# A change to a kernel

A Trainium2 kernel in raw Bass. Each change is traced through the code before it is run; then its result is given, and at the end why.

## The inputs

From the reference program:

~~~python
kernel_name = 'mk_rec_standalone_d1_rec_r8_b08e5a'
~~~

The reference program's inputs, by name, type and shape:

~~~text
r_dense_inputs: float32 [2048, 13]
r_sparse_inputs: int32 [2048, 26]
L0_rec_tables: float32 [26, 12500, 32]
L0_rec_w_z: float32 [26, 32, 256]
L0_rec_w_p: float32 [26, 26, 256]
L0_rec_l_b: float32 [256]
L0_rec_W1: float32 [269, 128]
L0_rec_b1: float32 [128]
L0_rec_Wf: float32 [128, 1]
L0_rec_bf: float32 [1]
~~~

## The kernel

This version passes the check below.

~~~python
from contextlib import ExitStack
import concourse.bass as bass
from concourse import mybir
F32 = mybir.dt.float32
I32 = mybir.dt.int32
U32 = mybir.dt.uint32
ALU = mybir.AluOpType
ACT = mybir.ActivationFunctionType
AX = mybir.AxisListType
P = 128
Q = 32
BANK = 512
DMA = 16
UNITS = [(0, 4), (4, 8), (8, 12), (12, 16)] + [(f, f + 1) for f in range(16, 26)]
STAGES = [(0, 4), (4, 8), (8, 10), (10, 12), (12, 13), (13, 14)] + [(f, f + 1) for f in range(14, 26)]
PAIRS = 384
def pnn_kernel(nc, dense, sparse, tables, w_z, w_low, w_high, l_b, W1, b1, Wf, bf, out):
    BATCH, NF = sparse.shape
    ND = dense.shape[1]
    _, VOCAB, E = tables.shape
    NP, H = w_low.shape
    H1 = W1.shape[1]
    TILES = BATCH // P
    PER = P // E
    CH = (NF + PER - 1) // PER
    LAST = NF - PER * (CH - 1)
    HALVES = H // P
    QUADS = P // Q
    K = BANK // P
    ROUNDS = TILES // K
    FIRST_TILES = K
    BLOCKS = NP // P
    NU = len(UNITS)
    NS = len(STAGES)
    MOVES = [(0, 4), (4, 6), (6, CH)]
    NM = len(MOVES)
    PAIR_MOVES = [(0, BLOCKS - 1), (BLOCKS - 1, BLOCKS)]
    NPM = len(PAIR_MOVES)
    COPIES = 4
    PRODS = 3
    def pairs_before(g):
        return g * (g + 1) // 2
    def stage_pairs(s):
        first, end = STAGES[s]
        return pairs_before(end) - pairs_before(first)
    def chunk_fields(j):
        return LAST if j == CH - 1 else PER
    def chunk_rows(j):
        return E * chunk_fields(j)
    def unit_of(f):
        return next(u for u, (first, end) in enumerate(UNITS) if first <= f < end)
    def move_of(j):
        return next(m for m, (first, end) in enumerate(MOVES) if first <= j < end)
    def pair_move_of(c):
        return next(m for m, (first, end) in enumerate(PAIR_MOVES) if first <= c < end)
    def stage_of(f):
        return next(s for s, (first, end) in enumerate(STAGES) if first <= f < end)
    NPAIRS = pairs_before(NF)
    MOST = max(stage_pairs(s) for s in range(NS))
    assert E == Q and PER == QUADS and BATCH % (P * K) == 0 and ND <= Q and H1 == P
    assert NPAIRS <= NP == PAIRS and NP % P == 0 and UNITS[-1][1] == STAGES[-1][1] == NF
    table_rows = tables.rearrange("f v e -> (f v) e")
    with ExitStack() as ctx:
        def sb(name, shape, dt=F32):
            return ctx.enter_context(nc.sbuf_tensor(name, shape, dt))
        def ps(name, shape):
            return ctx.enter_context(nc.psum_tensor(name, shape, F32))
        def sem(name):
            return ctx.enter_context(nc.semaphore(name))
        raw = sb("raw", [P, TILES, NF], I32)
        wrap = sb("wrap", [P, TILES, NF])
        bounded = sb("bounded", [P, TILES, NF])
        field_start = sb("field_start", [P, NF], I32)
        which = sb("which", [P, TILES, NF], U32)
        ident = sb("ident", [P, P])
        dense_in = sb("dense_in", [P, TILES, Q])
        dense_T = sb("dense_T", [ND, TILES, P])
        wz = sb("wz", [P, CH, H])
        w_pair = sb("w_pair", [P, BLOCKS, H])
        w_back = sb("w_back", [P, BLOCKS, H])
        w1 = sb("w1", [P, HALVES, H1])
        w1_dense = sb("w1_dense", [ND, H1])
        wf = sb("wf", [H1, 1])
        lb_col = sb("lb_col", [P, HALVES])
        b1_col = sb("b1_col", [H1, 1])
        bf_one = sb("bf_one", [1, 1])
        rows = sb("rows", [P, 2, NF, K, E])
        rows_T = sb("rows_T", [P, CH, PER, K, Q])
        field_rows = sb("field_rows", [P, CH, K, P])
        prod = sb("prod", [P, PRODS, K * MOST * E])
        pairs = sb("pairs", [P, K, NP])
        pairs_T = sb("pairs_T", [P, BLOCKS, K, QUADS, Q])
        pair_rows = sb("pair_rows", [P, BLOCKS, K, P])
        hidden0 = sb("hidden0", [P, HALVES, BANK])
        hidden1 = sb("hidden1", [H1, BANK])
        scores = sb("scores", [1, BATCH])
        ps_copy = ps("ps_copy", [P, COPIES, PER, K, E])
        ps_h0 = ps("ps_h0", [P, HALVES, BANK])
        ps_h1 = ps("ps_h1", [P, BANK])
        ps_end = ps("ps_end", [P, BANK])
        raw_in = sem("raw_in")
        rest_in = sem("rest_in")
        dense_loaded = sem("dense_loaded")
        wz_in = sem("wz_in")
        w_pair_in = sem("w_pair_in")
        mlp_in = sem("mlp_in")
        start_made = sem("start_made")
        ident_zero = sem("ident_zero")
        ident_made = sem("ident_made")
        wrap_made = sem("wrap_made")
        bounded_made = sem("bounded_made")
        which_made = sem("which_made")
        dense_zeroed = sem("dense_zeroed")
        pairs_zeroed = sem("pairs_zeroed")
        w_pair_made = sem("w_pair_made")
        dense_turned = sem("dense_turned")
        dense_made = sem("dense_made")
        landed = [[sem(f"landed_{r}_{u}") for u in range(NU)] for r in range(ROUNDS)]
        copied = sem("copied")
        multiplied = sem("multiplied")
        summed = sem("summed")
        rows_turned = sem("rows_turned")
        rows_laid = sem("rows_laid")
        pairs_turned = sem("pairs_turned")
        pairs_laid = sem("pairs_laid")
        lz_summed = sem("lz_summed")
        lp_summed = sem("lp_summed")
        hidden0_made = sem("hidden0_made")
        h1_summed = sem("h1_summed")
        hidden1_made = sem("hidden1_made")
        logit_made = sem("logit_made")
        scored = sem("scored")
        stored = sem("stored")
        MLP_LOADS = 6
        BLOCK_END = [next(g for g in range(NF) if pairs_before(g + 1) >= min(P * (c + 1), NPAIRS)) for c in range(BLOCKS)]
        block = ctx.enter_context(nc.Block())
        @block.sync
        def _(sp):
            indices = sparse.rearrange("(p t) f -> p t f", t=TILES)
            sp.dma_start(raw[:, 0:FIRST_TILES, :], indices[:, 0:FIRST_TILES, :]).then_inc(raw_in, DMA)
            sp.dma_start(raw[:, FIRST_TILES:, :], indices[:, FIRST_TILES:, :]).then_inc(rest_in, DMA)
            sp.wait_ge(dense_zeroed, 1)
            sp.dma_start(dense_in[:, :, 0:ND], dense.rearrange("(p t) d -> p t d", t=TILES)).then_inc(dense_loaded, DMA)
            wz_rows = w_z.rearrange("f e h -> (f e) h")
            sp.dma_start(wz[:, 0:CH - 1, :], wz_rows[0:(CH - 1) * P, :].rearrange("(j p) h -> p j h", p=P))\
                .then_inc(wz_in, DMA)
            sp.dma_start(wz[0:LAST * E, CH - 1, :], wz_rows[(CH - 1) * P:, :]).then_inc(wz_in, DMA)
            sp.dma_start(w_pair[:, :, :], w_low.rearrange("(c p) h -> p c h", p=P)).then_inc(w_pair_in, DMA)
            sp.dma_start(w_back[:, :, :], w_high.rearrange("(c p) h -> p c h", p=P)).then_inc(w_pair_in, DMA)
            sp.dma_start(w1[:, :, :], W1[0:H, :].rearrange("(c p) n -> p c n", p=P)).then_inc(mlp_in, DMA)
            sp.dma_start(w1_dense[:, :], W1[H:H + ND, :]).then_inc(mlp_in, DMA)
            sp.dma_start(wf[:, :], Wf[:, :]).then_inc(mlp_in, DMA)
            with nc.allow_non_contiguous_dma(reason="bias columns, a few hundred values"):
                sp.dma_start(lb_col[:, :], l_b.rearrange("(c p) -> p c", p=P)).then_inc(mlp_in, DMA)
                sp.dma_start(b1_col[:, :], b1.rearrange("(p o) -> p o", o=1)).then_inc(mlp_in, DMA)
            sp.dma_start(bf_one[:, :], bf.rearrange("(p o) -> p o", o=1)).then_inc(mlp_in, DMA)
            sp.wait_ge(scored, ROUNDS)
            sp.dma_start(out.rearrange("b o -> o b"), scores[:, :]).then_inc(stored, DMA)
            sp.wait_ge(stored, DMA)
        @block.gpsimd
        def _(pool):
            nc.gpsimd.iota(field_start[:, :], pattern=[[VOCAB, NF]], base=0, channel_multiplier=0)\
                .then_inc(start_made, 1)
            nc.gpsimd.memset(ident[:, :], 0.0).then_inc(ident_zero, 1)
            pool.wait_ge(ident_zero, 1)
            nc.gpsimd.affine_select(out=ident[:, :], in_=ident[:, :], compare_op=ALU.not_equal, fill=1.0, base=0,
                                    pattern=[[-1, P]], channel_multiplier=1).then_inc(ident_made, 1)
            for r in range(ROUNDS):
                if r == 0:
                    pool.wait_ge(which_made, 1)
                if r == 1:
                    pool.wait_ge(which_made, 2)
                if r >= 2:
                    pool.wait_ge(multiplied, NS * (r - 1))
                    pool.wait_ge(rows_turned, CH * (r - 1))
                for f in range(NF):
                    for k in range(K):
                        t = K * r + k
                        nc.gpsimd.indirect_dma_start(
                            rows[:, r % 2, f, k, :], None, table_rows,
                            bass.IndirectOffsetOnAxis(ap=which[:, t, f:f + 1], axis=0),
                        ).then_inc(landed[r][unit_of(f)], DMA)
        @block.vector
        def _(dve):
            def indices(n, first, end):
                part = (slice(None), slice(first, end), slice(None))
                nc.vector.tensor_scalar(wrap[part], raw[part], 0.0, float(VOCAB), ALU.is_lt, ALU.mult)\
                    .then_inc(wrap_made, 1)
                dve.wait_ge(wrap_made, n)
                nc.vector.scalar_tensor_tensor(out=bounded[part], in0=raw[part], scalar=float(VOCAB - 1),
                                               in1=wrap[part], op0=ALU.min, op1=ALU.add).then_inc(bounded_made, 1)
                dve.wait_ge(bounded_made, n)
                starts = field_start[:, :].rearrange("p (o f) -> p o f", o=1).broadcast_to([P, end - first, NF])
                nc.vector.scalar_tensor_tensor(out=which[part], in0=bounded[part], scalar=0.0, in1=starts,
                                               op0=ALU.max, op1=ALU.add).then_inc(which_made, 1)
            def products(n, s):
                first, end = STAGES[s]
                return prod[:, n % PRODS, 0:K * stage_pairs(s) * E].rearrange("p (k n e) -> p k n e", k=K, e=E)
            def multiply(r, s):
                n = NS * r + s
                first, end = STAGES[s]
                dve.wait_ge(copied, NU * r + unit_of(end - 1) + 1)
                if n >= PRODS:
                    dve.wait_ge(summed, n - PRODS + 1)
                for g in range(first, end):
                    u = unit_of(g)
                    own = ps_copy[:, (NU * r + u) % COPIES, g - UNITS[u][0], :, :].rearrange("p k (o e) -> p k o e", o=1)
                    at = pairs_before(g) - pairs_before(first)
                    ins = nc.vector.tensor_tensor(products(n, s)[:, :, at:at + g + 1, :],
                                                  own.broadcast_to([P, K, g + 1, E]),
                                                  rows[:, r % 2, 0:g + 1, :, :].rearrange("p f k e -> p k f e"), ALU.mult)
                ins.then_inc(multiplied, 1)
            def add_up(r, s):
                n = NS * r + s
                first, end = (pairs_before(g) for g in STAGES[s])
                dve.wait_ge(multiplied, n + 1)
                if r and s == 0:
                    dve.wait_ge(pairs_turned, BLOCKS * r)
                nc.vector.tensor_reduce(pairs[:, :, first:end], products(n, s), AX.X, ALU.add).then_inc(summed, 1)
            def turn_rows(r, j):
                n = chunk_fields(j)
                for u in range(unit_of(PER * j), unit_of(PER * j + n - 1) + 1):
                    first, end = UNITS[u]
                    dve.wait_ge(landed[r][u], DMA * K * (end - first))
                if r:
                    dve.wait_ge(rows_laid, NM * (r - 1) + move_of(j) + 1)
                nc.vector.transpose(rows_T[:, j, 0:n, :, :].rearrange("p f k b -> p (f k b)"),
                                    rows[:, r % 2, PER * j:PER * j + n, :, :].rearrange("p f k e -> p (f k e)"))\
                    .then_inc(rows_turned, 1)
            def turn_pairs(r, c):
                dve.wait_ge(summed, NS * r + stage_of(BLOCK_END[c]) + 1)
                if r:
                    dve.wait_ge(pairs_laid, NPM * (r - 1) + pair_move_of(c) + 1)
                nc.vector.transpose(pairs_T[:, c, :, :, :].rearrange("p k c b -> p k (c b)"),
                                    pairs[:, :, P * c:P * (c + 1)]).then_inc(pairs_turned, 1)
            dve.wait_ge(raw_in, DMA)
            dve.wait_ge(start_made, 1)
            indices(1, 0, FIRST_TILES)
            nc.vector.memset(dense_in[:, :, :], 0.0).then_inc(dense_zeroed, 1)
            dve.wait_ge(rest_in, DMA)
            indices(2, FIRST_TILES, TILES)
            nc.vector.memset(pairs[:, :, NPAIRS:NP], 0.0).then_inc(pairs_zeroed, 1)
            dve.wait_ge(pairs_zeroed, 1)
            dve.wait_ge(dense_turned, 1)
            for u in range(QUADS):
                ins = nc.vector.tensor_scalar(dense_T[:, u:TILES:QUADS, :],
                                              ps_end[Q * u:Q * u + ND, :].rearrange("d (g b) -> d g b", b=P),
                                              0.0, None, ALU.max)
            ins.then_inc(dense_made, 1)
            dve.wait_ge(w_pair_in, 2 * DMA)
            nc.vector.tensor_tensor(w_pair[:, :, :], w_pair[:, :, :], w_back[:, :, :], ALU.add).then_inc(w_pair_made, 1)
            for r in range(ROUNDS):
                for s in range(NS + 1):
                    if s < NS:
                        for j in range(CH):
                            if s == stage_of(UNITS[unit_of(PER * j + chunk_fields(j) - 1)][0]):
                                turn_rows(r, j)
                        multiply(r, s)
                    if s:
                        add_up(r, s - 1)
                        for c in range(BLOCKS):
                            if stage_of(BLOCK_END[c]) == s - 1:
                                turn_pairs(r, c)
        @block.scalar
        def _(act):
            def copy_fields(r, u):
                first, end = UNITS[u]
                n = NU * r + u - COPIES
                if n >= 0:
                    act.wait_ge(multiplied, NS * (n // NU) + stage_of(UNITS[n % NU][1] - 1) + 1)
                act.wait_ge(landed[r][u], DMA * K * (end - first))
                nc.scalar.copy(ps_copy[:, (NU * r + u) % COPIES, 0:end - first, :, :],
                               rows[:, r % 2, first:end, :, :]).then_inc(copied, 1)
            def lay_rows(r, m, q):
                first, end = MOVES[m]
                if q == 0:
                    act.wait_ge(rows_turned, CH * r + end)
                    if r:
                        act.wait_ge(lz_summed, CH * (r - 1) + end)
                for u in range(PER):
                    n = sum(u < chunk_fields(j) for j in range(first, end))
                    if n:
                        ins = nc.scalar.copy(field_rows[Q * u:Q * (u + 1), first:first + n, :, Q * q:Q * (q + 1)],
                                             rows_T[Q * q:Q * (q + 1), first:first + n, u, :, :])
                if q == QUADS - 1:
                    ins.then_inc(rows_laid, 1)
            def lay_pairs(r, m):
                first, end = PAIR_MOVES[m]
                act.wait_ge(pairs_turned, BLOCKS * r + end)
                if r:
                    act.wait_ge(lp_summed, BLOCKS * (r - 1) + end)
                for u in range(QUADS):
                    for q in range(QUADS):
                        ins = nc.scalar.copy(pair_rows[Q * u:Q * (u + 1), first:end, :, Q * q:Q * (q + 1)],
                                             pairs_T[Q * q:Q * (q + 1), first:end, :, u, :])
                ins.then_inc(pairs_laid, 1)
            def make_hidden0(r):
                if r == 0:
                    act.wait_ge(mlp_in, DMA * MLP_LOADS)
                else:
                    act.wait_ge(h1_summed, r)
                act.wait_ge(lp_summed, BLOCKS * (r + 1))
                for h in range(HALVES):
                    nc.scalar.activation(hidden0[:, h, :], ps_h0[:, h, :], ACT.Relu, bias=lb_col[:, h:h + 1])\
                        .then_inc(hidden0_made, 1)
            def make_hidden1(r):
                act.wait_ge(h1_summed, r + 1)
                if r:
                    act.wait_ge(logit_made, r)
                nc.scalar.activation(hidden1[:, :], ps_h1[:, :], ACT.Relu, bias=b1_col[:, 0:1])\
                    .then_inc(hidden1_made, 1)
            def make_scores(r):
                act.wait_ge(logit_made, r + 1)
                places = scores[:, :].rearrange("o (b t) -> o t b", t=TILES)[:, K * r:K * (r + 1), :]
                nc.scalar.activation(places, ps_end[0:1, :].rearrange("o (t b) -> o t b", b=P), ACT.Sigmoid,
                                     bias=bf_one[:, 0:1]).then_inc(scored, 1)
            for r in range(ROUNDS):
                for u, (first, end) in enumerate(UNITS):
                    copy_fields(r, u)
                    if r and first == 0:
                        lay_pairs(r - 1, 1)
                    if r and first == 8:
                        make_hidden0(r - 1)
                    if 15 <= end - 1 < 19:
                        lay_rows(r, 0, end - 16)
                    if r and first == 17:
                        make_hidden1(r - 1)
                    if r and first == 20:
                        make_scores(r - 1)
                    if first == 23:
                        lay_rows(r, 1, 0)
                        lay_rows(r, 1, 1)
                    if first == 24:
                        lay_rows(r, 1, 2)
                        lay_rows(r, 1, 3)
                lay_pairs(r, 0)
                for q in range(QUADS):
                    lay_rows(r, 2, q)
            lay_pairs(ROUNDS - 1, 1)
            make_hidden0(ROUNDS - 1)
            make_hidden1(ROUNDS - 1)
            make_scores(ROUNDS - 1)
        @block.tensor
        def _(pe):
            pe.wait_ge(ident_made, 1)
            pe.wait_ge(dense_loaded, DMA)
            for g in range(TILES // QUADS):
                ins = nc.tensor.transpose(ps_end[:, g * P:(g + 1) * P],
                                          dense_in[:, QUADS * g:QUADS * (g + 1), :].rearrange("p t d -> p (t d)"),
                                          ident[:, :])
            ins.then_inc(dense_turned, 1)
            pe.wait_ge(dense_made, 1)
            def sum_lz(r, j):
                if r == 0 and j == 0:
                    pe.wait_ge(wz_in, DMA * 2)
                if r and j == 0:
                    pe.wait_ge(hidden0_made, HALVES * r)
                pe.wait_ge(rows_laid, NM * r + move_of(j) + 1)
                n = chunk_rows(j)
                for h in range(HALVES):
                    ins = nc.tensor.matmul(ps_h0[:, h, :], wz[0:n, j, h * P:(h + 1) * P],
                                           field_rows[0:n, j, :, :].rearrange("p t b -> p (t b)"),
                                           start=(j == 0), stop=False)
                ins.then_inc(lz_summed, 1)
            def sum_lp(r, c):
                if r == 0 and c == 0:
                    pe.wait_ge(w_pair_made, 1)
                pe.wait_ge(pairs_laid, NPM * r + pair_move_of(c) + 1)
                for h in range(HALVES):
                    ins = nc.tensor.matmul(ps_h0[:, h, :], w_pair[:, c, h * P:(h + 1) * P],
                                           pair_rows[:, c, :, :].rearrange("p t b -> p (t b)"),
                                           start=False, stop=(c == BLOCKS - 1))
                ins.then_inc(lp_summed, 1)
            def sum_h1(r):
                if r == 0:
                    pe.wait_ge(mlp_in, DMA * MLP_LOADS)
                else:
                    pe.wait_ge(hidden1_made, r)
                nc.tensor.matmul(ps_h1[:, :], w1_dense[:, :],
                                 dense_T[:, K * r:K * (r + 1), :].rearrange("d t b -> d (t b)"), start=True, stop=False)
                for h in range(HALVES):
                    pe.wait_ge(hidden0_made, HALVES * r + h + 1)
                    ins = nc.tensor.matmul(ps_h1[:, :], w1[:, h, :], hidden0[:, h, :], start=False, stop=(h == HALVES - 1))
                ins.then_inc(h1_summed, 1)
            def sum_logit(r):
                pe.wait_ge(hidden1_made, r + 1)
                if r:
                    pe.wait_ge(scored, r)
                nc.tensor.matmul(ps_end[0:1, :], wf[:, :], hidden1[:, :], start=True, stop=True).then_inc(logit_made, 1)
            for r in range(ROUNDS):
                for j in range(MOVES[1][1]):
                    sum_lz(r, j)
                for c in range(*PAIR_MOVES[0]):
                    sum_lp(r, c)
                for j in range(*MOVES[2]):
                    sum_lz(r, j)
                for c in range(*PAIR_MOVES[1]):
                    sum_lp(r, c)
                sum_h1(r)
                sum_logit(r)
_INS = ['r_dense_inputs', 'r_sparse_inputs', 'L0_rec_tables', 'L0_rec_w_z', 'w_low', 'w_high', 'L0_rec_l_b',
        'L0_rec_W1', 'L0_rec_b1', 'L0_rec_Wf', 'L0_rec_bf']
def kernel(**inputs):
    import numpy as _np
    import concourse.bacc as _bacc
    from concourse import mybir as _mybir
    from concourse.bass_utils import run_bass_kernel_spmd as _run
    w_p = _np.asarray(inputs['L0_rec_w_p'])
    places = [(f, g) for g in range(w_p.shape[0]) for f in range(g + 1)]
    w_low = _np.zeros((PAIRS, w_p.shape[2]), w_p.dtype)
    w_high = _np.zeros_like(w_low)
    for i, (f, g) in enumerate(places):
        w_low[i] = w_p[f, g]
        if f < g:
            w_high[i] = w_p[g, f]
    laid = dict(inputs, w_low=w_low, w_high=w_high)
    nc = _bacc.Bacc("TRN2", target_bir_lowering=False, num_devices=1)
    arrays, args = {}, []
    for name in _INS:
        a = _np.ascontiguousarray(laid[name])
        arrays[f"in_{name}"] = a
        args.append(nc.dram_tensor(f"in_{name}", a.shape, _mybir.dt.from_np(a.dtype), kind="ExternalInput").ap())
    batch = inputs['r_dense_inputs'].shape[0]
    args.append(nc.dram_tensor("out_0", (batch, 1), _mybir.dt.float32, kind="ExternalOutput").ap())
    pnn_kernel(nc, *args)
    r = _run(nc, [arrays], core_ids=[0])
    return r.results[0]["out_0"]
~~~

## The check

Each version is built for the chip and then run in the instruction-level simulator with its race detector on. The run must end, and the outputs must be finite and agree with the reference within bounds. A version can fail by a data race, a semaphore race, a deadlock, NaN or inf, wrong values, a read of memory that it has not written, or a refusal by the build. The simulator fills memory that was never written with NaN and refuses most reads of bytes that still belong to an earlier tile. The race detector takes semaphore waits and drains, with what follows from them, as order. Queue order serves between TensorE's matmuls and transposes, except in the row-tile case below; on another engine it does not order a compute instruction's write after an earlier compute instruction's read, whatever the distance. It also counts as data races, when nothing orders them, two engines on one PSUM bank and 32-partition quadrant, reads included; two matmuls from different row tiles of one tiling mode into one bank and quadrant; and two Pool instructions in which different Q7 cores both read or both write the same 16 partitions, the cores being counted from each operand's start partition. A wait on an engine's compute instruction covers its earlier compute instructions. Most reads of SBUF or PSUM bytes last written under another tensor's name are refused, padding included.

## Change 1, to the kernel above

~~~diff
--- before.py
+++ after.py
@@ -32,10 +32,12 @@
     BLOCKS = NP // P
     NU = len(UNITS)
     NS = len(STAGES)
-    MOVES = [(0, 4), (4, 6), (6, CH)]
+    MOVES = [(0, 4), (4, CH - 1)]
     NM = len(MOVES)
-    PAIR_MOVES = [(0, BLOCKS - 1), (BLOCKS - 1, BLOCKS)]
-    NPM = len(PAIR_MOVES)
+    MOVED = CH - 1
+    TURNS = BLOCKS + 1
+    ROW_TURN = BLOCKS - 1
+    PAIR_TURN = [c if c < BLOCKS - 1 else BLOCKS for c in range(BLOCKS)]
     COPIES = 4
     PRODS = 3
     def pairs_before(g):
@@ -51,8 +53,6 @@
         return next(u for u, (first, end) in enumerate(UNITS) if first <= f < end)
     def move_of(j):
         return next(m for m, (first, end) in enumerate(MOVES) if first <= j < end)
-    def pair_move_of(c):
-        return next(m for m, (first, end) in enumerate(PAIR_MOVES) if first <= c < end)
     def stage_of(f):
         return next(s for s, (first, end) in enumerate(STAGES) if first <= f < end)
     NPAIRS = pairs_before(NF)
@@ -84,20 +84,19 @@
         lb_col = sb("lb_col", [P, HALVES])
         b1_col = sb("b1_col", [H1, 1])
         bf_one = sb("bf_one", [1, 1])
-        rows = sb("rows", [P, 2, NF, K, E])
-        rows_T = sb("rows_T", [P, CH, PER, K, Q])
+        rows = sb("rows", [P, 2, K, NF, E])
+        rows_T = sb("rows_T", [P, MOVED, K, PER, Q])
         field_rows = sb("field_rows", [P, CH, K, P])
         prod = sb("prod", [P, PRODS, K * MOST * E])
         pairs = sb("pairs", [P, K, NP])
-        pairs_T = sb("pairs_T", [P, BLOCKS, K, QUADS, Q])
         pair_rows = sb("pair_rows", [P, BLOCKS, K, P])
         hidden0 = sb("hidden0", [P, HALVES, BANK])
         hidden1 = sb("hidden1", [H1, BANK])
         scores = sb("scores", [1, BATCH])
-        ps_copy = ps("ps_copy", [P, COPIES, PER, K, E])
+        ps_copy = ps("ps_copy", [P, COPIES, K, PER, E])
         ps_h0 = ps("ps_h0", [P, HALVES, BANK])
         ps_h1 = ps("ps_h1", [P, BANK])
-        ps_end = ps("ps_end", [P, BANK])
+        ps_turn = ps("ps_turn", [P, BANK])
         raw_in = sem("raw_in")
         rest_in = sem("rest_in")
         dense_loaded = sem("dense_loaded")
@@ -121,8 +120,8 @@
         summed = sem("summed")
         rows_turned = sem("rows_turned")
         rows_laid = sem("rows_laid")
-        pairs_turned = sem("pairs_turned")
-        pairs_laid = sem("pairs_laid")
+        turned = sem("turned")
+        evicted = sem("evicted")
         lz_summed = sem("lz_summed")
         lp_summed = sem("lp_summed")
         hidden0_made = sem("hidden0_made")
@@ -172,12 +171,13 @@
                     pool.wait_ge(which_made, 2)
                 if r >= 2:
                     pool.wait_ge(multiplied, NS * (r - 1))
-                    pool.wait_ge(rows_turned, CH * (r - 1))
+                    pool.wait_ge(rows_turned, MOVED * (r - 1))
+                    pool.wait_ge(turned, TURNS * (r - 2) + ROW_TURN + 1)
                 for f in range(NF):
                     for k in range(K):
                         t = K * r + k
                         nc.gpsimd.indirect_dma_start(
-                            rows[:, r % 2, f, k, :], None, table_rows,
+                            rows[:, r % 2, k, f, :], None, table_rows,
                             bass.IndirectOffsetOnAxis(ap=which[:, t, f:f + 1], axis=0),
                         ).then_inc(landed[r][unit_of(f)], DMA)
         @block.vector
@@ -204,18 +204,18 @@
                     dve.wait_ge(summed, n - PRODS + 1)
                 for g in range(first, end):
                     u = unit_of(g)
-                    own = ps_copy[:, (NU * r + u) % COPIES, g - UNITS[u][0], :, :].rearrange("p k (o e) -> p k o e", o=1)
+                    own = ps_copy[:, (NU * r + u) % COPIES, :, g - UNITS[u][0], :].rearrange("p k (o e) -> p k o e", o=1)
                     at = pairs_before(g) - pairs_before(first)
                     ins = nc.vector.tensor_tensor(products(n, s)[:, :, at:at + g + 1, :],
                                                   own.broadcast_to([P, K, g + 1, E]),
-                                                  rows[:, r % 2, 0:g + 1, :, :].rearrange("p f k e -> p k f e"), ALU.mult)
+                                                  rows[:, r % 2, :, 0:g + 1, :], ALU.mult)
                 ins.then_inc(multiplied, 1)
             def add_up(r, s):
                 n = NS * r + s
                 first, end = (pairs_before(g) for g in STAGES[s])
                 dve.wait_ge(multiplied, n + 1)
                 if r and s == 0:
-                    dve.wait_ge(pairs_turned, BLOCKS * r)
+                    dve.wait_ge(turned, TURNS * r)
                 nc.vector.tensor_reduce(pairs[:, :, first:end], products(n, s), AX.X, ALU.add).then_inc(summed, 1)
             def turn_rows(r, j):
                 n = chunk_fields(j)
@@ -224,15 +224,9 @@
                     dve.wait_ge(landed[r][u], DMA * K * (end - first))
                 if r:
                     dve.wait_ge(rows_laid, NM * (r - 1) + move_of(j) + 1)
-                nc.vector.transpose(rows_T[:, j, 0:n, :, :].rearrange("p f k b -> p (f k b)"),
-                                    rows[:, r % 2, PER * j:PER * j + n, :, :].rearrange("p f k e -> p (f k e)"))\
+                nc.vector.transpose(rows_T[:, j, :, 0:n, :].rearrange("p k f b -> p k (f b)"),
+                                    rows[:, r % 2, :, PER * j:PER * j + n, :].rearrange("p k f e -> p k (f e)"))\
                     .then_inc(rows_turned, 1)
-            def turn_pairs(r, c):
-                dve.wait_ge(summed, NS * r + stage_of(BLOCK_END[c]) + 1)
-                if r:
-                    dve.wait_ge(pairs_laid, NPM * (r - 1) + pair_move_of(c) + 1)
-                nc.vector.transpose(pairs_T[:, c, :, :, :].rearrange("p k c b -> p k (c b)"),
-                                    pairs[:, :, P * c:P * (c + 1)]).then_inc(pairs_turned, 1)
             dve.wait_ge(raw_in, DMA)
             dve.wait_ge(start_made, 1)
             indices(1, 0, FIRST_TILES)
@@ -244,7 +238,7 @@
             dve.wait_ge(dense_turned, 1)
             for u in range(QUADS):
                 ins = nc.vector.tensor_scalar(dense_T[:, u:TILES:QUADS, :],
-                                              ps_end[Q * u:Q * u + ND, :].rearrange("d (g b) -> d g b", b=P),
+                                              ps_turn[Q * u:Q * u + ND, :].rearrange("d (g b) -> d g b", b=P),
                                               0.0, None, ALU.max)
             ins.then_inc(dense_made, 1)
             dve.wait_ge(w_pair_in, 2 * DMA)
@@ -252,15 +246,12 @@
             for r in range(ROUNDS):
                 for s in range(NS + 1):
                     if s < NS:
-                        for j in range(CH):
+                        for j in range(MOVED):
                             if s == stage_of(UNITS[unit_of(PER * j + chunk_fields(j) - 1)][0]):
                                 turn_rows(r, j)
                         multiply(r, s)
                     if s:
                         add_up(r, s - 1)
-                        for c in range(BLOCKS):
-                            if stage_of(BLOCK_END[c]) == s - 1:
-                                turn_pairs(r, c)
         @block.scalar
         def _(act):
             def copy_fields(r, u):
@@ -269,31 +260,35 @@
                 if n >= 0:
                     act.wait_ge(multiplied, NS * (n // NU) + stage_of(UNITS[n % NU][1] - 1) + 1)
                 act.wait_ge(landed[r][u], DMA * K * (end - first))
-                nc.scalar.copy(ps_copy[:, (NU * r + u) % COPIES, 0:end - first, :, :],
-                               rows[:, r % 2, first:end, :, :]).then_inc(copied, 1)
+                nc.scalar.copy(ps_copy[:, (NU * r + u) % COPIES, :, 0:end - first, :],
+                               rows[:, r % 2, :, first:end, :]).then_inc(copied, 1)
             def lay_rows(r, m, q):
                 first, end = MOVES[m]
                 if q == 0:
-                    act.wait_ge(rows_turned, CH * r + end)
+                    act.wait_ge(rows_turned, MOVED * r + end)
                     if r:
                         act.wait_ge(lz_summed, CH * (r - 1) + end)
                 for u in range(PER):
                     n = sum(u < chunk_fields(j) for j in range(first, end))
                     if n:
                         ins = nc.scalar.copy(field_rows[Q * u:Q * (u + 1), first:first + n, :, Q * q:Q * (q + 1)],
-                                             rows_T[Q * q:Q * (q + 1), first:first + n, u, :, :])
+                                             rows_T[Q * q:Q * (q + 1), first:first + n, :, u, :])
                 if q == QUADS - 1:
                     ins.then_inc(rows_laid, 1)
-            def lay_pairs(r, m):
-                first, end = PAIR_MOVES[m]
-                act.wait_ge(pairs_turned, BLOCKS * r + end)
-                if r:
-                    act.wait_ge(lp_summed, BLOCKS * (r - 1) + end)
-                for u in range(QUADS):
-                    for q in range(QUADS):
-                        ins = nc.scalar.copy(pair_rows[Q * u:Q * (u + 1), first:end, :, Q * q:Q * (q + 1)],
-                                             pairs_T[Q * q:Q * (q + 1), first:end, :, u, :])
-                ins.then_inc(pairs_laid, 1)
+            def evict(r, i):
+                act.wait_ge(turned, TURNS * r + i + 1)
+                if i == ROW_TURN:
+                    n = chunk_rows(CH - 1)
+                    if r:
+                        act.wait_ge(lz_summed, CH * r)
+                    nc.scalar.copy(field_rows[0:n, CH - 1, :, :].rearrange("p k b -> p (k b)"), ps_turn[0:n, :])\
+                        .then_inc(evicted, 1)
+                else:
+                    c = PAIR_TURN.index(i)
+                    if r:
+                        act.wait_ge(lp_summed, BLOCKS * (r - 1) + c + 1)
+                    nc.scalar.copy(pair_rows[:, c, :, :].rearrange("p k b -> p (k b)"), ps_turn[:, :])\
+                        .then_inc(evicted, 1)
             def make_hidden0(r):
                 if r == 0:
                     act.wait_ge(mlp_in, DMA * MLP_LOADS)
@@ -312,19 +307,22 @@
             def make_scores(r):
                 act.wait_ge(logit_made, r + 1)
                 places = scores[:, :].rearrange("o (b t) -> o t b", t=TILES)[:, K * r:K * (r + 1), :]
-                nc.scalar.activation(places, ps_end[0:1, :].rearrange("o (t b) -> o t b", b=P), ACT.Sigmoid,
+                nc.scalar.activation(places, ps_h1[0:1, :].rearrange("o (t b) -> o t b", b=P), ACT.Sigmoid,
                                      bias=bf_one[:, 0:1]).then_inc(scored, 1)
             for r in range(ROUNDS):
                 for u, (first, end) in enumerate(UNITS):
                     copy_fields(r, u)
                     if r and first == 0:
-                        lay_pairs(r - 1, 1)
+                        evict(r - 1, ROW_TURN)
+                        evict(r - 1, PAIR_TURN[-1])
                     if r and first == 8:
                         make_hidden0(r - 1)
                     if 15 <= end - 1 < 19:
                         lay_rows(r, 0, end - 16)
                     if r and first == 17:
                         make_hidden1(r - 1)
+                    if first == 19:
+                        evict(r, PAIR_TURN[0])
                     if r and first == 20:
                         make_scores(r - 1)
                     if first == 23:
@@ -333,10 +331,9 @@
                     if first == 24:
                         lay_rows(r, 1, 2)
                         lay_rows(r, 1, 3)
-                lay_pairs(r, 0)
-                for q in range(QUADS):
-                    lay_rows(r, 2, q)
-            lay_pairs(ROUNDS - 1, 1)
+                evict(r, PAIR_TURN[1])
+            evict(ROUNDS - 1, ROW_TURN)
+            evict(ROUNDS - 1, PAIR_TURN[-1])
             make_hidden0(ROUNDS - 1)
             make_hidden1(ROUNDS - 1)
             make_scores(ROUNDS - 1)
@@ -345,17 +342,39 @@
             pe.wait_ge(ident_made, 1)
             pe.wait_ge(dense_loaded, DMA)
             for g in range(TILES // QUADS):
-                ins = nc.tensor.transpose(ps_end[:, g * P:(g + 1) * P],
+                ins = nc.tensor.transpose(ps_turn[:, g * P:(g + 1) * P],
                                           dense_in[:, QUADS * g:QUADS * (g + 1), :].rearrange("p t d -> p (t d)"),
                                           ident[:, :])
             ins.then_inc(dense_turned, 1)
             pe.wait_ge(dense_made, 1)
+            def free_turn(r, i):
+                if r or i:
+                    pe.wait_ge(evicted, TURNS * r + i)
+            def turn_pairs(r, c):
+                pe.wait_ge(summed, NS * r + stage_of(BLOCK_END[c]) + 1)
+                free_turn(r, PAIR_TURN[c])
+                for k in range(K):
+                    ins = nc.tensor.transpose(ps_turn[:, k * P:(k + 1) * P], pairs[:, k, P * c:P * (c + 1)], ident[:, :])
+                ins.then_inc(turned, 1)
+            def turn_rows(r):
+                n = chunk_rows(CH - 1)
+                for u in range(unit_of(PER * (CH - 1)), NU):
+                    first, end = UNITS[u]
+                    pe.wait_ge(landed[r][u], DMA * K * (end - first))
+                free_turn(r, ROW_TURN)
+                for k in range(K):
+                    ins = nc.tensor.transpose(ps_turn[0:n, k * P:(k + 1) * P],
+                                              rows[:, r % 2, k, PER * (CH - 1):NF, :].rearrange("p f e -> p (f e)"), ident[:, :])
+                ins.then_inc(turned, 1)
             def sum_lz(r, j):
                 if r == 0 and j == 0:
                     pe.wait_ge(wz_in, DMA * 2)
                 if r and j == 0:
                     pe.wait_ge(hidden0_made, HALVES * r)
-                pe.wait_ge(rows_laid, NM * r + move_of(j) + 1)
+                if j < MOVED:
+                    pe.wait_ge(rows_laid, NM * r + move_of(j) + 1)
+                else:
+                    pe.wait_ge(evicted, TURNS * r + ROW_TURN + 1)
                 n = chunk_rows(j)
                 for h in range(HALVES):
                     ins = nc.tensor.matmul(ps_h0[:, h, :], wz[0:n, j, h * P:(h + 1) * P],
@@ -365,7 +384,7 @@
             def sum_lp(r, c):
                 if r == 0 and c == 0:
                     pe.wait_ge(w_pair_made, 1)
-                pe.wait_ge(pairs_laid, NPM * r + pair_move_of(c) + 1)
+                pe.wait_ge(evicted, TURNS * r + PAIR_TURN[c] + 1)
                 for h in range(HALVES):
                     ins = nc.tensor.matmul(ps_h0[:, h, :], w_pair[:, c, h * P:(h + 1) * P],
                                            pair_rows[:, c, :, :].rearrange("p t b -> p (t b)"),
@@ -375,7 +394,7 @@
                 if r == 0:
                     pe.wait_ge(mlp_in, DMA * MLP_LOADS)
                 else:
-                    pe.wait_ge(hidden1_made, r)
+                    pe.wait_ge(scored, r)
                 nc.tensor.matmul(ps_h1[:, :], w1_dense[:, :],
                                  dense_T[:, K * r:K * (r + 1), :].rearrange("d t b -> d (t b)"), start=True, stop=False)
                 for h in range(HALVES):
@@ -384,18 +403,20 @@
                 ins.then_inc(h1_summed, 1)
             def sum_logit(r):
                 pe.wait_ge(hidden1_made, r + 1)
-                if r:
-                    pe.wait_ge(scored, r)
-                nc.tensor.matmul(ps_end[0:1, :], wf[:, :], hidden1[:, :], start=True, stop=True).then_inc(logit_made, 1)
+                nc.tensor.matmul(ps_h1[0:1, :], wf[:, :], hidden1[:, :], start=True, stop=True).then_inc(logit_made, 1)
             for r in range(ROUNDS):
-                for j in range(MOVES[1][1]):
+                turn_pairs(r, 0)
+                for j in range(*MOVES[0]):
                     sum_lz(r, j)
-                for c in range(*PAIR_MOVES[0]):
-                    sum_lp(r, c)
-                for j in range(*MOVES[2]):
+                sum_lp(r, 0)
+                turn_pairs(r, 1)
+                for j in range(*MOVES[1]):
                     sum_lz(r, j)
-                for c in range(*PAIR_MOVES[1]):
-                    sum_lp(r, c)
+                turn_rows(r)
+                sum_lp(r, 1)
+                turn_pairs(r, BLOCKS - 1)
+                sum_lz(r, CH - 1)
+                sum_lp(r, BLOCKS - 1)
                 sum_h1(r)
                 sum_logit(r)
 _INS = ['r_dense_inputs', 'r_sparse_inputs', 'L0_rec_tables', 'L0_rec_w_z', 'w_low', 'w_high', 'L0_rec_l_b',
~~~

### Trace

1. The diff, hunk by hunk.
 - Constants: `MOVES` becomes [(0,4),(4,6)] (CH = ceil(26/4) = 7, LAST = 2), NM = 2, MOVED = 6, TURNS = 4, ROW_TURN = 2, PAIR_TURN = [0,1,3]; `PAIR_MOVES` goes.
 - Buffers: `rows` is [P,2,K,NF,E], `rows_T` [P,6,K,PER,Q]; `pairs_T` goes; `ps_copy` is [P,COPIES,K,PER,E]; `ps_end` becomes `ps_turn`.
 - Semaphores: `turned` and `evicted` replace `pairs_turned` and `pairs_laid`.
 - Pool: new waits for r >= 2 and a new gather destination.
 - Vector: new operand order in `multiply`, `turn_rows`; `add_up` waits on `turned`; `turn_pairs` leaves.
 - Scalar: `evict` replaces `lay_pairs`; the score is read from `ps_h1`.
 - TensorE: transposes of pairs and of the last chunk; the logit goes to `ps_h1[0:1]`; loop order changes.

2. Space. `ps_copy` holds 4 x 4 x 4 x 32 x 4 B = 8 KiB, four banks; `ps_h0` takes HALVES banks, `ps_h1` one, `ps_turn` one. With H = 256 that is 8 banks, unchanged. SBUF shrinks by `pairs_T` and part of `rows_T`.

3. Operand shapes on Vector. `products` is [P,K,n,E]; `own.broadcast_to([P,K,g+1,E])` comes from `ps_copy[:, slot, :, g-first, :]`, [P,K,E], and `rows[:, r%2, :, 0:g+1, :]` is [P,K,g+1,E]. The shapes agree, and one input is in PSUM. `turn_rows` uses output [P,K,n*32] and input the same for j < 6, n = 4. The removed `turn_pairs` had the same 3-D form with a 32-column block, so `p k (f b)` is contiguous in 128. Blocks of 32x32 then put, in partition 32q+e, column (k,f,b), the value of row 32q+b, field f, element e.

4. `lay_rows` reads `rows_T[Q*q:Q*(q+1), first:first+n, :, u, :]`, [32,n,K,32], into `field_rows[Q*u:..., first:first+n, :, Q*q:...]`, [32,n,K,32]. Field u's element e lands on partition 32u+e, column (k, 32q+b). `wz` rows are (f e), so the values match. All j < 6 have four fields, so n is 4 or 2.

5. TensorE transposes. `pairs[:, k, P*c:P*(c+1)]` is [128,128] into 128 fp32 columns at k*128; four fill one bank. The output has partition = pair, column = batch in tile k, as `pair_rows` needs. For rows, `rows[:, r%2, k, 24:26, :].rearrange("p f e -> p (f e)")` is [128,64] with f stride E, so it merges; output `ps_turn[0:64, k*128...]`. The identity is [128,128] and K = 128. Each transpose is a fresh overwrite; a later `first_mm` clears bits in the bank but not data, as the Trainium skill's PSUM page says, and nothing accumulates there. Whether columns 95-127 of `pairs` c=2 are written: NPAIRS = 351, and 351:384 is memset before; the sums cover the rest.

6. Is the memset of `pairs` ordered with TensorE? Vector waits `pairs_zeroed` before the later ops, and TensorE waits `summed`, incremented later on Vector. Closed.

7. `BLOCK_END`: pairs_before(16) = 136 >= 128 gives g = 15; pairs_before(23) = 276 >= 256 gives g = 22; 351 gives g = 25. The stages of 15, 22, 25 are 7, 14, 17 (stage s = f-8 for f >= 14; NS = 18). Block 1's columns 128-255 need g up to 22, and `summed` >= 18r+15 covers it.

8. The `ps_turn` chain. Turn order on PE is pairs 0, pairs 1, rows, pairs 2, indices 0,1,2,3; `free_turn` waits `evicted` >= 4r+i. Scalar's order is evict 0 (first == 19), evict 1 (end of round), then in round r+1 at first == 0 evict 2 and 3. The count i+1 thus names one eviction. The first turn (r=0,i=0) overwrites the dense transposes read by Vector; `pe.wait_ge(dense_made, 1)` precedes it, and Vector's later instruction covers the earlier ones.

9. Deadlock check, round 0. PE: turn_pairs(0,0) waits `summed` >= 8, i.e. stage 7 (field 15). Vector stage 7 needs copies to unit 3, with no PE involvement. Vector `turn_rows`: chunk 0..3 ends in units 0..3, UNITS first 0,4,8,12 give stages 0,1,2,4; chunk 4 (fields 16-19) unit 7, field 19, stage 11; chunk 5 field 23, stage 15. Scalar: unit 3 (end 16) lay_rows(0,0,0) waits `rows_turned` >= 4, at Vector stage 4, before multiply(0,4). That needs copies only to unit 2 for earlier stages; stage 4's turn itself waits only landed. Fine.

10. Scalar unit 7 (first 19): copy waits `multiplied` of n = 3 (stage 7). evict(0,0) then waits `turned` >= 1, from PE after `summed` >= 8. Add_up of stage 7 comes after multiply(0,8) (field 16, unit 4, already copied). PE has nothing before it but the dense work and, for r = 0, nothing else. Scalar then continues. sum_lz(0,0..3) wait `rows_laid` >= 1, incremented at unit 6 (end 19, q = 3). sum_lp(0,0) waits `evicted` >= 1. turn_pairs(0,1) waits `summed` >= 15 and `evicted` >= 1.

11. Unit 11 (first 23): lay_rows(0,1,0) waits `rows_turned` >= 6, at Vector stage 15. Before it Vector must run multiply up to stage 14 (field 22, unit 10, copied) and summed to 13. Fine. After unit 13, evict(0,1) waits `turned` >= 2: stage 14 summed. Round 1 begins: copy_fields(1,0) has n = 14-4 = 10, waits `multiplied` of field 22. Then evict(0,2) waits `turned` >= 3: PE turn_rows(0) needs sum_lz(0,4..5), `rows_laid` >= 2, done at first == 24, then landed and `evicted` >= 2. PE then runs sum_lp(0,1) on `evicted` >= 2, turn_pairs(0,2) on `summed` >= 18 and `evicted` >= 3. Vector's stage 17 needs copied unit 13 only. evict(0,3) waits `turned` >= 4. No cycle.

12. Round 1: does Vector block Scalar? add_up(1,0) waits `turned` >= 4, all four turns of round 0; PE reaches it after evict 2, which Scalar issues after copy_fields(1,0). That copy waits only on round-0 products. Vector multiply(1,0) waits `copied` >= 15. Fine. PE after turn 3: sum_lz(0,6) on `evicted` >= 3, sum_lp(0,2) on 4, sum_h1(0). hidden0 is at first == 8 in round 1: copy_fields(1,1) and (1,2) wait on multiplied fields 23, 24 of round 0. Then make_hidden0 waits `lp_summed` >= 3. hidden1 comes at first == 17, before turn_pairs(1,0) on PE. sum_logit(0) waits `hidden1_made` >= 1, so turn_pairs(1,0) comes after it. evict(1,0) at first == 19 comes later than hidden1 at 17. Scores at 20 come after evict at 19; does PE turn_pairs(1,0) need scores? No: the logit does not wait for `scored`. sum_h1(1) waits `scored` >= 1, much later.

13. Between hidden1 at 17 and lay_rows(1,0,q) at ends 16-19, lay_rows waits `lz_summed` >= 7*0+4: done. Units 4-7 copies wait multiplied for units 0-3 of round 1: Vector reaches stage 7 after `turned` >= 4 and no hidden dependence. Closed.

14. `ps_h1` sharing. sum_logit writes row 0 while hidden1's read of the bank is done: `hidden1_made` >= r+1. The `start=True` write clears quadrant 0 bits, with that group ended. make_scores reads row 0 after `logit_made`; sum_h1(r+1) waits `scored` >= r+1, as `pe.wait_ge(scored, r)`. The removed `hidden1_made` wait is covered by sum_logit's own. Also hidden1 overwrite in make_hidden1(r) waits `logit_made` >= r. The logit matmul has K = 128, so the row tile is the full array.

15. Row tiles. sum_lz with n = 64 (last chunk) uses K = 64 against K = 128 into the same `ps_h0` banks; sum_h1 uses K = ND and K = 128 into `ps_h1`. Both existed in the passing version, with the smaller-K matmul now sitting between full ones at the same place in the group. Are these different row tiles of one tiling mode? They start at partition 0, so the row position is the same. Flags: j=0 start, c=2 stop; sum_lz(6) lies before sum_lp(2). Order is sound.

16. Same-bank conflicts on `ps_turn`: PE writes against Scalar reads are ordered by `turned`/`evicted`. The 64-partition evict touches quadrants 0-1; the next turn waits anyway.

17. WAR on SBUF. `pairs`: add_up(r,0) waits `turned` >= 4r; later add_ups follow on Vector after that wait. `pair_rows[:,c]`: evict waits `lp_summed` >= 3(r-1)+c+1. sum_lp order is c = 0,1,2, so the count names it. `field_rows[0:64,6]`: waits `lz_summed` >= 7r; good. lay_rows m=1 waits 7(r-1)+6. Order of sum_lz j is 0..6. Good.

18. `rows` reuse at r >= 2: the slot r%2 was read in round r-2 by Vector multiply (`multiplied` >= 18(r-1)), Vector transposes (`rows_turned` >= 6(r-1)), Scalar copies (followed by multiplies that waited `copied`), and PE turn (`turned` >= 4(r-2)+3, turn 2 of round r-2). All covered. Does the new Pool wait cause a cycle? Round 2's gathers wait on round 0's turn, which needs only evictions fed by round 1's unit 0 copy, already gathered. No cycle.

19. `rows_T` reuse: turn_rows(r,j) waits `rows_laid` >= 2(r-1)+move+1; Scalar's last q copy increments. `rows_laid` order is m=0 then m=1 each round. Closed. `landed` on PE: units from unit_of(24) = 12 to 13, DMA*K each. Both Vector and Scalar also wait on those; multiple waiters are fine. Vector no longer waits landed for fields 24-25 directly: multiply(r,16) reads `rows` 24 after `copied` of unit 12, and Scalar waited landed there. That order is transitive, so stage 17 likewise.

20. `ps_copy` bank conflict: with shape [K,PER,E] a slot is still 2 KiB, one bank. Scalar writes slot (n)%4 while Vector reads others; the wait on `multiplied` is unchanged. A one-field unit writes [P,K,1,32] strided, within its slot. Fine.

21. Operand limits: lay_rows now has destination [32,n,K,32] and source [32,n,K,32], partition plus three dims; source steps 512, 128, 1. The multiply's operands have at most three free dims, `own` with a zero step. `evict` copies run flat. `rows` is fp32, and so are transposes and identity, so dtypes match. Scalar's source copies at partition starts 0/32/64/96 are as before.

22. End of program: after ROUNDS, evict(R-1,2) and (R-1,3) run, then hidden0, hidden1, scores. sum_h1(R-1) waits `scored` >= R-1, incremented in the last round at first == 20. The PE identity wait comes first. Closed.

23. Weighing. No fault was met. The riskiest access is the PE read of `rows` for the last chunk against later gathers, closed by `pool.wait_ge(turned, TURNS * (r - 2) + ROW_TURN + 1)`; next is the logit sharing `ps_h1`, closed by `pe.wait_ge(scored, r)`. The forecast is that it passes.

Verdict before the run: it passes the check (chance of passing: 85 in 100).

### Result

The version passed the check. It also gave the right result on a Trainium2 chip.

## Why change 1 passed

A near version was refused by the build:

~~~text
AssertionError: matmul: the stationary operand (lhsT) lowers to [[6656, 128], [128, 2], [1, 32]], which must be a [K, M] pattern with exactly one free dimension (got 3 dims including the partition dim); slice or rearrange lhsT so its free dims merge (the compiler back end: "RHS AP can only have one free dimension")
  line 446, in kernel: pnn_kernel(nc, *args)
  line 340, in pnn_kernel: @block.tensor
  line 415, in _: turn_rows(r)
  line 366, in turn_rows: ins = nc.tensor.transpose(ps_turn[0:n, k * P:(k + 1) * P],
~~~

From that version to this one (the hunks that bear on the fault; 5 others are left out):

~~~diff
--- before.py
+++ after.py
@@ -85,6 +85,6 @@
         b1_col = sb("b1_col", [H1, 1])
         bf_one = sb("bf_one", [1, 1])
-        rows = sb("rows", [P, 2, NF, K, E])
-        rows_T = sb("rows_T", [P, MOVED, PER, K, Q])
+        rows = sb("rows", [P, 2, K, NF, E])
+        rows_T = sb("rows_T", [P, MOVED, K, PER, Q])
         field_rows = sb("field_rows", [P, CH, K, P])
         prod = sb("prod", [P, PRODS, K * MOST * E])
@@ -178,5 +178,5 @@
                         t = K * r + k
                         nc.gpsimd.indirect_dma_start(
-                            rows[:, r % 2, f, k, :], None, table_rows,
+                            rows[:, r % 2, k, f, :], None, table_rows,
                             bass.IndirectOffsetOnAxis(ap=which[:, t, f:f + 1], axis=0),
                         ).then_inc(landed[r][unit_of(f)], DMA)
@@ -365,5 +365,5 @@
                 for k in range(K):
                     ins = nc.tensor.transpose(ps_turn[0:n, k * P:(k + 1) * P],
-                                              rows[:, r % 2, PER * (CH - 1):NF, k, :], ident[:, :])
+                                              rows[:, r % 2, k, PER * (CH - 1):NF, :].rearrange("p f e -> p (f e)"), ident[:, :])
                 ins.then_inc(turned, 1)
             def sum_lz(r, j):
~~~

The riskiest new operand is the TensorE transpose of the last chunk, which reads `rows` directly as the stationary operand. The message states the rule: the stationary operand must be "a [K, M] pattern with exactly one free dimension".

The near version kept `rows` as `[P, 2, NF, K, E]` and read `rows[:, r % 2, PER * (CH - 1):NF, k, :]`. Between two fields at one k lie K*E = 4*32 = 128 elements, while a field is 32 long. The free dims [128, 2], [1, 32] cannot merge, and the build refused them.

This version declares `rows = sb("rows", [P, 2, K, NF, E])`. For a fixed k the field step is E = 32, so `.rearrange("p f e -> p (f e)")` gives one run of 64. The partition step stays 2*26*4*32 = 6656. The gather writes `rows[:, r % 2, k, f, :]`, in the same order. The kernel before the change kept fields outermost too, but there the Vector engine transposed that chunk, with f, k and e merged, so TensorE never met that stride.

Order also holds. `free_turn` makes each turn after the first overwrite `ps_turn` only after the previous eviction; the first follows `dense_made`. `pe.wait_ge(scored, r)` protects the logit row in `ps_h1`. `pool.wait_ge(turned, TURNS * (r - 2) + ROW_TURN + 1)` keeps later gathers off rows that TensorE still reads. The version passed the check and gave the right result on a chip.

The trace in hindsight. The forecast was right. Step 5 decided it: "f stride E, so it merges" is exactly what separates this version from the refused one.

Step 18 is false in "needs only evictions fed by round 1's unit 0 copy". Turn 2 of round 0 waits `evicted` >= 2, met by evictions 0 and 1, both issued in round 0; the absence of a cycle still follows. Step 12 is false in "That copy waits only on round-0 products": it also waits `landed[1][0]`, which round-1 gathers supply after `which_made` reaches 2.

Step 19 is false in "Both Vector and Scalar also wait on those": Vector's `turn_rows` now stops at chunk 5, whose last unit is 11, so for units 12 and 13 only Scalar and TensorE wait on `landed`; the step's own later sentence says so, and the order through `copied` still holds.

Step 2 rested on an H of 256; the build's acceptance shows that the banks fit. The pass settles the deadlock doubts of steps 9 to 13.

To carry over. When a transpose moves from the Vector engine to TensorE, work out the element steps of the stationary slice and check that its free dims merge into one; if they do not, slice or rearrange it so that they do; here the buffer's dimension order and its writers changed with it.
